# A change to a kernel

A Trainium2 kernel in Tile. Each change is traced through the code before it is run; then its result is given, and at the end why.

## The inputs

From the reference program:

~~~python
kernel_name = 'mk_recurrent_d1_jaxref_r4_19e06c'
def setup_inputs(seed: int=0):
    np.random.seed(seed)
    _w = jnp.asarray
    def _L0_attn_setup():
        import jax, jax.numpy as jnp
        import numpy as np
        EMBED_DIM = 256
        NUM_HEADS = 16
        CONTEXT = 250
        MAX_PERIOD = 10000.0
        HEAD_DIM = EMBED_DIM // NUM_HEADS
        def _apply_rope(q, k):
            B, H, T, D = q.shape
            ds = jnp.arange(D // 2, dtype=jnp.float32)
            freqs = jnp.exp(ds * (-np.log(MAX_PERIOD) * 2.0 / D))
            ts = jnp.arange(T, dtype=jnp.float32)
            ang = ts[:, None] * freqs[None, :]
            cos = jnp.cos(ang)
            sin = jnp.sin(ang)
            def rot(x):
                xr = x.reshape(B, H, T, D // 2, 2)
                xa, xb = (xr[..., 0], xr[..., 1])
                ya = xa * cos - xb * sin
                yb = xa * sin + xb * cos
                return jnp.stack([ya, yb], axis=-1).reshape(B, H, T, D)
            return (rot(q), rot(k))
        key = jax.random.key(seed)
        k1, k2, k3 = jax.random.split(key, 3)
        B, T = (2, 512)
        query = jax.random.normal(k1, (B, T, EMBED_DIM), jnp.float32)
        in_proj_w = jax.random.normal(k2, (3 * EMBED_DIM, EMBED_DIM), jnp.float32) * EMBED_DIM ** (-0.5)
        out_proj_w = jax.random.normal(k3, (EMBED_DIM, EMBED_DIM), jnp.float32) * EMBED_DIM ** (-0.5)
        return {'query': query, 'in_proj_w': in_proj_w, 'out_proj_w': out_proj_w}
    _L0_attn_in = _L0_attn_setup()
    def _L0_ffn_setup():
        import jax, jax.numpy as jnp
        import numpy as np
        import math
        D_IN = 256
        FEATURES = (1024, 1024, 256)
        BATCH, SEQ = (8, 512)
        def _conn_dense(kernel_bool, x):
            w = jnp.where(kernel_bool, jnp.float32(1.0), jnp.float32(-1.0))
            return x @ w
        key = jax.random.key(seed)
        kx, kk0, kk1, kk2 = jax.random.split(key, 4)
        x = jax.random.normal(kx, (BATCH, SEQ, D_IN), dtype=jnp.float32)
        k0 = jax.random.randint(kk0, (2 * D_IN, FEATURES[0]), 0, 2).astype(jnp.bool_)
        k1 = jax.random.randint(kk1, (FEATURES[0], FEATURES[1]), 0, 2).astype(jnp.bool_)
        k2 = jax.random.randint(kk2, (FEATURES[1], FEATURES[2]), 0, 2).astype(jnp.bool_)
        s0 = jnp.asarray(1.0 / math.sqrt(2 * D_IN), dtype=jnp.float32)
        s1 = jnp.asarray(1.0 / math.sqrt(FEATURES[0]), dtype=jnp.float32)
        s2 = jnp.asarray(1.0 / math.sqrt(FEATURES[1]), dtype=jnp.float32)
        return {'x': x, 'k0': k0, 'k1': k1, 'k2': k2, 's0': s0, 's1': s1, 's2': s2}
    _L0_ffn_in = _L0_ffn_setup()
    _d = {'L0_attn_query': _L0_attn_in['query'], 'L0_attn_in_proj_w': _L0_attn_in['in_proj_w'], 'L0_attn_out_proj_w': _L0_attn_in['out_proj_w'], 'L0_ffn_k0': _L0_ffn_in['k0'], 'L0_ffn_k1': _L0_ffn_in['k1'], 'L0_ffn_k2': _L0_ffn_in['k2'], 'L0_ffn_s0': _L0_ffn_in['s0'], 'L0_ffn_s1': _L0_ffn_in['s1'], 'L0_ffn_s2': _L0_ffn_in['s2']}
    _x0 = _d['L0_attn_query']
    _d['L0_attn_query'] = jax.random.normal(jax.random.fold_in(jax.random.key(seed), 1), (8, 512, 256), dtype=_x0.dtype)
    del _x0
    return _d
~~~

## The kernel

This version passes the check below.

~~~python
from contextlib import ExitStack
import concourse.bass as bass
import concourse.tile as tile
from concourse import mybir
from concourse.bass import ds, ts
from concourse.masks import make_identity
from concourse._compat import with_exitstack
F32 = mybir.dt.float32
U8 = mybir.dt.uint8
AF = mybir.ActivationFunctionType
ALU = mybir.AluOpType
HEADS = 16
CONTEXT = 250
MAX_PERIOD = 10000.0
EPS = 1e-5
MASKED = -1e30
@with_exitstack
def tile_attention_times_gated_ffn(
    ctx: ExitStack,
    tc: tile.TileContext,
    x: bass.AP,
    w_qkv: bass.AP,
    w_o: bass.AP,
    k0: bass.AP,
    k1: bass.AP,
    k2: bass.AP,
    s0: bass.AP,
    s1: bass.AP,
    s2: bass.AP,
    rope: bass.AP,
    out: bass.AP,
):
    nc = tc.nc
    P = 128
    B, T, E = x.shape
    H = HEADS
    D = E // H
    NT = T // P
    EC = E // P
    F0, F1 = k0.shape[1], k1.shape[1]
    NF0, NF1 = F0 // P, F1 // P
    WIN = 3 * P
    assert CONTEXT <= 2 * P and D == 16 and EC == 2 and NT == 4
    const = ctx.enter_context(tc.tile_pool(name="const", bufs=1))
    xpool = ctx.enter_context(tc.tile_pool(name="xpool", bufs=3))
    seq = ctx.enter_context(tc.tile_pool(name="seq", bufs=2))
    once = ctx.enter_context(tc.tile_pool(name="once", bufs=1))
    work = ctx.enter_context(tc.tile_pool(name="work", bufs=2))
    small = ctx.enter_context(tc.tile_pool(name="small", bufs=6))
    PSUM = bass.MemoryType.PSUM
    ps_s = ctx.enter_context(tc.tile_pool(name="ps_s", bufs=2, space=PSUM))
    ps_t = ctx.enter_context(tc.tile_pool(name="ps_t", bufs=2, space=PSUM))
    ps_o = ctx.enter_context(tc.tile_pool(name="ps_o", bufs=2, space=PSUM))
    ps_m = ctx.enter_context(tc.tile_pool(name="ps_m", bufs=2, space=PSUM))
    xs = {}
    def load_x(b):
        xs[b] = xpool.tile([P, NT, E], F32, tag="x", name=f"x_{b}")
        nc.sync.dma_start(xs[b], x[b].rearrange("(t p) e -> p t e", p=P))
    load_x(0)
    wqkv_sb = const.tile([P, EC, 3 * E], F32, name="wqkv_sb")
    nc.scalar.dma_start(wqkv_sb, w_qkv.rearrange("(c p) f -> p c f", p=P))
    rope_sb = const.tile([P, 2, NT, D], F32, name="rope_sb")
    for i in range(2):
        nc.sync.dma_start(rope_sb[:, i], rope[i].rearrange("(t p) d -> p t d", p=P))
    s_sb = const.tile([P, 3], F32, name="s_sb")
    for i, s in enumerate((s0, s1, s2)):
        nc.sync.dma_start(s_sb[:, i : i + 1], s.partition_broadcast(P))
    wo_sb = const.tile([P, EC, E], F32, name="wo_sb")
    nc.scalar.dma_start(wo_sb, w_o.rearrange("(c p) f -> p c f", p=P))
    raw = ctx.enter_context(ExitStack())
    raw_pool = raw.enter_context(tc.tile_pool(name="raw", bufs=1))
    kb0 = raw_pool.tile([P, 2 * EC, F0], U8, name="kb0")
    nc.scalar.dma_start(kb0, k0.rearrange("(c p) f -> p c f", p=P))
    kb1 = raw_pool.tile([P, NF0, F1], U8, name="kb1")
    nc.scalar.dma_start(kb1, k1.rearrange("(c p) f -> p c f", p=P))
    kb2 = raw_pool.tile([P, NF1, E], U8, name="kb2")
    nc.scalar.dma_start(kb2, k2.rearrange("(c p) f -> p c f", p=P))
    load_x(1)
    ident = const.tile([P, P], F32, name="ident")
    make_identity(nc, ident)
    mask = const.tile([P, WIN], F32, name="mask")
    nc.gpsimd.memset(mask, 0.0)
    nc.gpsimd.affine_select(
        out=mask, in_=mask, compare_op=ALU.is_ge, fill=MASKED,
        base=2 * P, pattern=[[-1, WIN]], channel_multiplier=1,
    )
    nc.gpsimd.affine_select(
        out=mask, in_=mask, compare_op=ALU.is_ge, fill=MASKED,
        base=CONTEXT - 1 - 2 * P, pattern=[[1, WIN]], channel_multiplier=-1,
    )
    minus_half = const.tile([P, NT], F32, name="minus_half")
    nc.gpsimd.memset(minus_half, -0.5)
    q_pads, v_pads = [], []
    for i in range(2):
        qp = const.tile([P, 2, E], F32, name=f"q_pad{i}")
        nc.vector.memset(qp, 0.0)
        q_pads.append(qp)
        vp = const.tile([P, NT, H, 2 * D], F32, name=f"v_pad{i}")
        nc.gpsimd.memset(vp, 1.0)
        v_pads.append(vp)
    w0_sb = const.tile([P, EC, F0], F32, name="w0_sb")
    w1_sb = const.tile([P, NF0, F1], F32, name="w1_sb")
    w2_sb = const.tile([P, NF1, E], F32, name="w2_sb")
    scales = const.tile([P, 3], F32, name="scales")
    def make_weights():
        nc.vector.tensor_tensor(w0_sb, kb0[:, :EC, :], kb0[:, EC:, :], ALU.subtract)
        for c in range(NF0):
            nc.gpsimd.tensor_scalar(w1_sb[:, c], kb1[:, c], 2.0, -1.0, ALU.mult, ALU.add)
        nc.gpsimd.tensor_scalar(w2_sb, kb2, 2.0, -1.0, ALU.mult, ALU.add)
        for i, by in enumerate((4.0, 2.0, -1.0)):
            nc.vector.tensor_scalar(
                scales[:, i : i + 1], s_sb[:, i : i + 1], by, None, ALU.mult
            )
    def prepare(b):
        st = {
            "xnT": seq.tile([P, EC, T], F32, tag="xnT", name=f"xnT_{b}"),
            "qT": seq.tile([P, 2, EC, T], F32, tag="qT", name=f"qT_{b}"),
            "kT": seq.tile([P, EC, T], F32, tag="kT", name=f"kT_{b}"),
            "v": v_pads[b % 2],
        }
        mv = small.tile([P, NT, 2], F32, tag="mv", name=f"mv_{b}")
        rstd = small.tile([P, NT], F32, tag="rstd", name=f"rstd_{b}")
        def stats():
            for t in range(NT):
                bn = small.tile([P, 6], F32, tag="bn", name=f"bn_{b}_{t}")
                nc.vector.bn_stats(bn, xs[b][:, t, :])
                nc.vector.bn_aggr(mv[:, t, :], bn)
            nc.vector.tensor_scalar(rstd, mv[:, :, 1], EPS, None, ALU.add)
            nc.gpsimd.tensor_tensor(rstd, rstd, minus_half, ALU.pow)
        def norm(t):
            xn = work.tile([P, E], F32, tag="xn", name=f"xn_{b}_{t}")
            nc.vector.tensor_scalar(
                xn, xs[b][:, t, :], mv[:, t, 0:1], rstd[:, t : t + 1],
                ALU.subtract, ALU.mult,
            )
            pt = ps_m.tile([P, EC, P], F32, tag="mm", name=f"xnT_ps_{b}_{t}")
            for c in range(EC):
                nc.tensor.transpose(pt[:, c, :], xn[:, ts(c, P)], ident)
            nc.scalar.copy(st["xnT"][:, :, ts(t, P)], pt)
        def qkv(t):
            qk = ps_m.tile([P, 2 * H, D], F32, tag="mm", name=f"qk_{b}_{t}")
            v = ps_m.tile([P, H, D], F32, tag="mm", name=f"v_{b}_{t}")
            for po, cols in ((qk, slice(0, 2 * E)), (v, slice(2 * E, 3 * E))):
                for c in range(EC):
                    nc.tensor.matmul(
                        po.rearrange("p h d -> p (h d)"),
                        st["xnT"][:, c, ts(t, P)],
                        wqkv_sb[:, c, cols],
                        start=(c == 0),
                        stop=(c == EC - 1),
                    )
            nc.scalar.copy(st["v"][:, t, :, 0:D], v)
            cos = rope_sb[:, 0, t : t + 1, :].to_broadcast([P, 2 * H, D])
            sin = rope_sb[:, 1, t : t + 1, :].to_broadcast([P, 2 * H, D])
            by_cos = work.tile([P, 2 * H, D], F32, tag="by_cos", name=f"by_cos_{b}_{t}")
            by_sin = work.tile([P, 2 * H, D], F32, tag="by_sin", name=f"by_sin_{b}_{t}")
            nc.vector.tensor_tensor(by_cos, qk, cos, ALU.mult)
            for i in range(2):
                nc.vector.tensor_tensor(
                    by_sin[:, :, i::2], qk[:, :, 1 - i :: 2], sin[:, :, i::2], ALU.mult
                )
            qp = q_pads[t % 2]
            for par in range(2):
                a, s = (
                    z[:, :H].rearrange("p (j two) d -> p j two d", two=2)[:, :, par]
                    for z in (by_cos, by_sin)
                )
                o = qp[:, par].rearrange("p (j two d) -> p j two d", two=2, d=D)
                nc.gpsimd.tensor_tensor(o[:, :, par], a, s, ALU.add)
            k = work.tile([P, H, D], F32, tag="k", name=f"k_{b}_{t}")
            nc.gpsimd.tensor_tensor(k, by_cos[:, H:], by_sin[:, H:], ALU.add)
            st["rot", t] = qp, k.rearrange("p h d -> p (h d)")
        def turn(t):
            qp, k = st.pop(("rot", t))
            pq = ps_m.tile([P, 2, EC, P], F32, tag="mm", name=f"qT_ps_{b}_{t}")
            for par in range(2):
                for c in range(EC):
                    nc.tensor.transpose(pq[:, par, c, :], qp[:, par, ts(c, P)], ident)
            for par in range(2):
                nc.scalar.copy(st["qT"][:, par, :, ts(t, P)], pq[:, par])
            pk = ps_m.tile([P, EC, P], F32, tag="mm", name=f"kT_ps_{b}_{t}")
            for c in range(EC):
                nc.tensor.transpose(pk[:, c, :], k[:, ts(c, P)], ident)
            nc.vector.tensor_copy(st["kT"][:, :, ts(t, P)], pk)
        units = [stats, lambda: norm(0)]
        for t in range(NT):
            if t + 1 < NT:
                units.append(lambda t=t: (norm(t + 1), qkv(t)))
            else:
                units.append(lambda t=t: qkv(t))
            units.append(lambda t=t: turn(t))
        return st, units
    def ffn(b, st):
        h1 = hpool.tile([P, NF0, T], F32, tag="h1", name=f"h1_{b}")
        h2 = hpool.tile([P, NF1, T], F32, tag="h2", name=f"h2_{b}")
        def layer(dst, src, w, nc_in, scale, f):
            ph = ps_m.tile([P, T], F32, tag="mm", name=f"h_ps_{b}_{f}")
            for c in range(nc_in):
                nc.tensor.matmul(
                    ph, w[:, c, ts(f, P)], src[:, c, :],
                    start=(c == 0), stop=(c == nc_in - 1),
                )
            nc.scalar.activation(dst[:, f, :], ph, AF.Relu, scale=scale)
        def last(t):
            if t == 0:
                st["gate"] = once.tile([P, NT, E], F32, tag="gate", name=f"gate_{b}")
            gate = st["gate"]
            pz = ps_m.tile([P, E], F32, tag="mm", name=f"z_ps_{b}_{t}")
            for c in range(NF1):
                nc.tensor.matmul(
                    pz, h2[:, c, ts(t, P)], w2_sb[:, c, :],
                    start=(c == 0), stop=(c == NF1 - 1),
                )
            den = work.tile([P, E], F32, tag="den", name=f"den_{b}_{t}")
            nc.scalar.activation(den, pz, AF.Exp, scale=scales[:, 2:3])
            z = work.tile([P, E], F32, tag="z", name=f"z_{b}_{t}")
            nc.vector.tensor_scalar(z, pz, s_sb[:, 2:3], None, ALU.mult)
            nc.gpsimd.tensor_scalar(den, den, 1.0, None, ALU.add)
            nc.vector.reciprocal(den, den)
            nc.gpsimd.tensor_tensor(gate[:, t, :], z, den, ALU.mult)
        units = []
        for f in range(NF0):
            units.append(
                lambda f=f: layer(h1, st["xnT"], w0_sb, EC, scales[:, 0:1], f)
            )
        for f in range(NF1):
            units.append(lambda f=f: layer(h2, h1, w1_sb, NF0, scales[:, 1:2], f))
        for t in range(NT):
            units.append(lambda t=t: last(t))
        return units
    pairs = [
        (8 * c + 2 * r + par, 8 * c + 2 * (r + 1) + par)
        for c in range(EC)
        for par in range(2)
        for r in (0, 2)
    ]
    def scores(b, st, t, h):
        j0 = max(0, t - 2)
        n = (t + 1 - j0) * P
        par, c, r = h % 2, h // 8, 32 * (h % 8 // 2)
        sc = ps_s.tile([P, WIN], F32, tag="sc", name=f"sc_{b}_{t}_{h}")
        nc.tensor.matmul(
            sc[:, :n],
            st["qT"][r : r + 32, par, c, ts(t, P)],
            st["kT"][r : r + 32, c, ds(j0 * P, n)],
            start=True,
            stop=True,
        )
        neg = probs.tile([P, WIN], F32, tag="neg", name=f"neg_{b}_{t}_{h}")
        low = small.tile([P, 1], F32, tag="low", name=f"low_{b}_{t}_{h}")
        nc.vector.tensor_tensor_reduce(
            out=neg[:, :n], in0=sc[:, :n], in1=mask[:, WIN - n :],
            scale=-(D ** -0.5), scalar=3e38, op0=ALU.add, op1=ALU.min, accum_out=low,
        )
        p = probs.tile([P, WIN], F32, tag="p", name=f"p_{b}_{t}_{h}")
        nc.scalar.activation(p[:, :n], neg[:, :n], AF.Exp, bias=low, scale=-1.0)
        return p
    def values(b, st, t, h, p, po):
        j0 = max(0, t - 2)
        nk = t + 1 - j0
        pt = ps_t.tile([P, 3, P], F32, tag="pt", name=f"pt_{b}_{t}_{h}")
        for j in range(nk):
            nc.tensor.transpose(pt[:, j, :], p[:, ts(j, P)], ident)
        pT = probs.tile([P, 3, P], F32, tag="pT", name=f"pT_{b}_{t}_{h}")
        if h % 4 < 2:
            nc.vector.tensor_copy(pT[:, :nk], pt[:, :nk])
        else:
            nc.scalar.copy(pT[:, :nk], pt[:, :nk])
        i = h % 4
        def weighted():
            for j in range(nk):
                nc.tensor.matmul(
                    po[32 * i : 32 * i + 32, h // 4, :],
                    st["v"][:, j0 + j, h, :],
                    pT[:, j, :],
                    start=(j == 0),
                    stop=(j == nk - 1),
                )
        return weighted
    def finish(b, st, t, po):
        oT = work.tile([P, 4, P], F32, tag="oT", name=f"oT_{b}_{t}")
        nc.scalar.copy(oT, po)
        def normalise():
            pn = ps_m.tile([P, H, 2 * D], F32, tag="mm", name=f"o_ps_{b}_{t}")
            for k in range(4):
                nc.tensor.transpose(
                    pn[:, 4 * k : 4 * k + 4, :].rearrange("p h d -> p (h d)"),
                    oT[:, k, :],
                    ident,
                )
            rs = small.tile([P, H, 1], F32, tag="rs", name=f"rs_{b}_{t}")
            nc.vector.reciprocal(rs, pn[:, :, D : D + 1])
            o = work.tile([P, H, D], F32, tag="o", name=f"o_{b}_{t}")
            nc.vector.tensor_tensor(
                o, pn[:, :, 0:D], rs.to_broadcast([P, H, D]), ALU.mult
            )
            st["o", t] = o.rearrange("p h d -> p (h d)")
        def turn():
            o = st.pop(("o", t))
            pn = ps_m.tile([P, EC, P], F32, tag="mm", name=f"on_ps_{b}_{t}")
            for c in range(EC):
                nc.tensor.transpose(pn[:, c, :], o[:, ts(c, P)], ident)
            onT = work.tile([P, EC, P], F32, tag="onT", name=f"onT_{b}_{t}")
            nc.vector.tensor_copy(onT, pn)
            st["onT", t] = onT
        def project():
            onT = st.pop(("onT", t))
            if t == 0:
                st["att"] = once.tile([P, NT, E], F32, tag="att", name=f"att_{b}")
            pp = ps_m.tile([P, E], F32, tag="mm", name=f"att_ps_{b}_{t}")
            for c in range(EC):
                nc.tensor.matmul(
                    pp, onT[:, c, :], wo_sb[:, c, :],
                    start=(c == 0), stop=(c == EC - 1),
                )
            nc.scalar.copy(st["att"][:, t, :], pp)
        return [normalise, turn, project]
    def combine(b, st, t):
        att = st["att"][:, t, :]
        nc.vector.tensor_tensor(att, att, st["gate"][:, t, :], ALU.mult)
        nc.gpsimd.tensor_tensor(att, att, xs[b][:, t, :], ALU.add)
        nc.sync.dma_start(out[b, ts(t, P), :], att)
    st, units = prepare(0)
    for u in units[:2]:
        u()
    make_weights()
    raw.close()
    probs = ctx.enter_context(tc.tile_pool(name="probs", bufs=3))
    hpool = ctx.enter_context(tc.tile_pool(name="hpool", bufs=1))
    for u in units[2:]:
        u()
    late = []
    for b in range(B):
        if b + 2 < B:
            load_x(b + 2)
        fillers = ffn(b, st)
        nxt = None
        if b + 1 < B:
            nxt, ahead = prepare(b + 1)
            gap = len(fillers) / len(ahead)
            for i, u in enumerate(ahead):
                fillers.insert(int(i * gap) + i, u)
        steps = [(t, pr) for t in range(NT) for pr in pairs]
        every = len(fillers) / len(steps)
        done = 0
        pending = None
        po = None
        for n, (t, pr) in enumerate(steps + [(None, None)]):
            if t is not None:
                if pr is pairs[0]:
                    po_now = ps_o.tile([P, 4, P], F32, tag="po", name=f"po_{b}_{t}")
                cur = (t, pr, [scores(b, st, t, h) for h in pr], po_now)
            else:
                cur = None
            if pending is not None:
                pt_, ppr, ps, ppo = pending
                weighted = [
                    values(b, st, pt_, h, p, ppo) for h, p in zip(ppr, ps, strict=True)
                ]
            if late:
                late.pop(0)()
            while done < len(fillers) and done < (n + 1) * every:
                fillers[done]()
                done += 1
            if pending is not None:
                for w in weighted:
                    w()
                if ppr is pairs[-1]:
                    late += finish(b, st, pt_, ppo)
            pending = cur
        late += [
            lambda b=b, st=st: [combine(b, st, t) for t in range(NT)]
        ]
        st = nxt
    for u in late:
        u()
def _rope(t, d):
    import numpy as np
    i = np.arange(d // 2, dtype=np.float32)
    freqs = np.exp(i * np.float32(-np.log(MAX_PERIOD) * 2.0 / d)).astype(np.float32)
    ang = np.arange(t, dtype=np.float32)[:, None] * freqs[None, :]
    cos, sin = np.cos(ang), np.sin(ang)
    both = np.stack([cos, cos], -1), np.stack([-sin, sin], -1)
    return np.stack([z.reshape(t, d) for z in both]).astype(np.float32)
def kernel(**inputs):
    import numpy as np
    import concourse.bacc as bacc
    from concourse.bass_utils import run_bass_kernel_spmd
    given = {k: np.asarray(v) for k, v in inputs.items()}
    x = given["L0_attn_query"]
    B, T, E = x.shape
    laid_out = {
        "x": x,
        "w_qkv": given["L0_attn_in_proj_w"].T,
        "w_o": given["L0_attn_out_proj_w"].T,
        "k0": given["L0_ffn_k0"],
        "k1": given["L0_ffn_k1"],
        "k2": given["L0_ffn_k2"],
        "s0": given["L0_ffn_s0"].reshape(1),
        "s1": given["L0_ffn_s1"].reshape(1),
        "s2": given["L0_ffn_s2"].reshape(1),
        "rope": _rope(T, E // HEADS),
    }
    nc = bacc.Bacc("TRN2", target_bir_lowering=False, num_devices=1)
    arrays, args = {}, []
    for name, a in laid_out.items():
        a = np.ascontiguousarray(a)
        arrays[f"in_{name}_dram"] = a
        args.append(
            nc.dram_tensor(
                f"in_{name}_dram", a.shape, mybir.dt.from_np(a.dtype), kind="ExternalInput"
            ).ap()
        )
    args.append(nc.dram_tensor("out_dram", (B, T, E), F32, kind="ExternalOutput").ap())
    with tile.TileContext(nc) as tc:
        tile_attention_times_gated_ffn(tc, *args)
    r = run_bass_kernel_spmd(nc, [arrays], core_ids=[0])
    return r.results[0]["out_dram"]
~~~

## The check

Each version is built for the chip and then run in the instruction-level simulator with its race detector on. The run must end, and the outputs must be finite and agree with the reference within bounds. A version can fail by a data race, a semaphore race, a deadlock, NaN or inf, wrong values, a read of memory that it has not written, or a refusal by the build. The simulator fills memory that was never written with NaN and refuses most reads of bytes that still belong to an earlier tile. Tile gives a tile its slot at its first write; tiles of one tag take their slots in the order in which the code first writes them, while other ready work may be reordered; a deadlock over slots is found when the kernel is built.

## Change 1, to the kernel above

~~~diff
--- before.py
+++ after.py
@@ -6,6 +6,7 @@
 from concourse.masks import make_identity
 from concourse._compat import with_exitstack
 F32 = mybir.dt.float32
+F32R = mybir.dt.float32r
 U8 = mybir.dt.uint8
 AF = mybir.ActivationFunctionType
 ALU = mybir.AluOpType
@@ -95,25 +96,41 @@
         qp = const.tile([P, 2, E], F32, name=f"q_pad{i}")
         nc.vector.memset(qp, 0.0)
         q_pads.append(qp)
-        vp = const.tile([P, NT, H, 2 * D], F32, name=f"v_pad{i}")
+        vp = const.tile([P, NT, H * (D + 1) + D], F32, name=f"v_pad{i}")
         nc.gpsimd.memset(vp, 1.0)
         v_pads.append(vp)
-    w0_sb = const.tile([P, EC, F0], F32, name="w0_sb")
-    w1_sb = const.tile([P, NF0, F1], F32, name="w1_sb")
-    w2_sb = const.tile([P, NF1, E], F32, name="w2_sb")
-    scales = const.tile([P, 3], F32, name="scales")
+    w0_sb = const.tile([P, EC, F0], F32R, name="w0_sb")
+    w1_sb = const.tile([P, NF0, F1], F32R, name="w1_sb")
+    w2_sb = const.tile([P, NF1, E], F32R, name="w2_sb")
+    sgn = const.tile([P, 3], F32, name="sgn")
+    sgn2 = const.tile([P, 3], F32, name="sgn2")
+    sgnn = const.tile([P, 3], F32, name="sgnn")
+    scales = const.tile([P, 2], F32, name="scales")
     def make_weights():
-        nc.vector.tensor_tensor(w0_sb, kb0[:, :EC, :], kb0[:, EC:, :], ALU.subtract)
+        nc.vector.tensor_scalar(sgn2, s_sb, 0.0, None, ALU.is_gt)
+        nc.vector.tensor_scalar(sgnn, s_sb, 0.0, None, ALU.is_lt)
+        nc.vector.tensor_tensor(sgn, sgn2, sgnn, ALU.subtract)
+        nc.vector.tensor_scalar(sgn2, sgn, 2.0, None, ALU.mult)
+        nc.vector.tensor_scalar(sgnn, sgn, -1.0, None, ALU.mult)
+        w0_raw = raw_pool.tile([P, EC, F0], F32, name="w0_raw")
+        nc.vector.tensor_tensor(w0_raw, kb0[:, :EC, :], kb0[:, EC:, :], ALU.subtract)
+        nc.vector.tensor_scalar(w0_sb, w0_raw, sgn[:, 0:1], None, ALU.mult)
         for c in range(NF0):
-            nc.gpsimd.tensor_scalar(w1_sb[:, c], kb1[:, c], 2.0, -1.0, ALU.mult, ALU.add)
+            nc.gpsimd.tensor_scalar(
+                w1_sb[:, c], kb1[:, c], sgn2[:, 1:2], sgnn[:, 1:2], ALU.mult, ALU.add
+            )
         nc.gpsimd.tensor_scalar(w2_sb, kb2, 2.0, -1.0, ALU.mult, ALU.add)
-        for i, by in enumerate((4.0, 2.0, -1.0)):
-            nc.vector.tensor_scalar(
-                scales[:, i : i + 1], s_sb[:, i : i + 1], by, None, ALU.mult
-            )
+        mag = small.tile([P, 3], F32, name="mag")
+        nc.vector.tensor_tensor(mag, s_sb, sgn, ALU.mult)
+        nc.vector.tensor_scalar(
+            mag[:, 0:1], mag[:, 0:1], 8.0, mag[:, 1:2], ALU.mult, ALU.mult
+        )
+        nc.vector.tensor_tensor(scales[:, 0:1], mag[:, 0:1], s_sb[:, 2:3], ALU.mult)
+        nc.vector.tensor_scalar(scales[:, 1:2], scales[:, 0:1], -1.0, None, ALU.mult)
     def prepare(b):
         st = {
-            "xnT": seq.tile([P, EC, T], F32, tag="xnT", name=f"xnT_{b}"),
+            "xh": seq.tile([P, EC, T], F32R, tag="xh", name=f"xh_{b}"),
+            "xl": seq.tile([P, EC, T], F32R, tag="xl", name=f"xl_{b}"),
             "qT": seq.tile([P, 2, EC, T], F32, tag="qT", name=f"qT_{b}"),
             "kT": seq.tile([P, EC, T], F32, tag="kT", name=f"kT_{b}"),
             "v": v_pads[b % 2],
@@ -136,20 +153,29 @@
             pt = ps_m.tile([P, EC, P], F32, tag="mm", name=f"xnT_ps_{b}_{t}")
             for c in range(EC):
                 nc.tensor.transpose(pt[:, c, :], xn[:, ts(c, P)], ident)
-            nc.scalar.copy(st["xnT"][:, :, ts(t, P)], pt)
+            hi = st["xh"][:, :, ts(t, P)]
+            nc.scalar.copy(hi, pt)
+            xnT = work.tile([P, EC, P], F32, tag="xnT", name=f"xnT_{b}_{t}")
+            nc.vector.tensor_copy(xnT, pt)
+            st["xnT", t] = xnT
+            nc.vector.tensor_tensor(
+                st["xl"][:, :, ts(t, P)], pt, hi.bitcast(F32), ALU.subtract
+            )
         def qkv(t):
             qk = ps_m.tile([P, 2 * H, D], F32, tag="mm", name=f"qk_{b}_{t}")
             v = ps_m.tile([P, H, D], F32, tag="mm", name=f"v_{b}_{t}")
+            xnT = st.pop(("xnT", t))
             for po, cols in ((qk, slice(0, 2 * E)), (v, slice(2 * E, 3 * E))):
                 for c in range(EC):
                     nc.tensor.matmul(
                         po.rearrange("p h d -> p (h d)"),
-                        st["xnT"][:, c, ts(t, P)],
+                        xnT[:, c, :],
                         wqkv_sb[:, c, cols],
                         start=(c == 0),
                         stop=(c == EC - 1),
                     )
-            nc.scalar.copy(st["v"][:, t, :, 0:D], v)
+            vs = st["v"][:, t, : H * (D + 1)].rearrange("p (h d) -> p h d", d=D + 1)
+            nc.scalar.copy(vs[:, :, 0:D], v)
             cos = rope_sb[:, 0, t : t + 1, :].to_broadcast([P, 2 * H, D])
             sin = rope_sb[:, 1, t : t + 1, :].to_broadcast([P, 2 * H, D])
             by_cos = work.tile([P, 2 * H, D], F32, tag="by_cos", name=f"by_cos_{b}_{t}")
@@ -190,43 +216,64 @@
                 units.append(lambda t=t: qkv(t))
             units.append(lambda t=t: turn(t))
         return st, units
+    TH = T // 2
     def ffn(b, st):
-        h1 = hpool.tile([P, NF0, T], F32, tag="h1", name=f"h1_{b}")
-        h2 = hpool.tile([P, NF1, T], F32, tag="h2", name=f"h2_{b}")
-        def layer(dst, src, w, nc_in, scale, f):
-            ph = ps_m.tile([P, T], F32, tag="mm", name=f"h_ps_{b}_{f}")
+        hs = {}
+        def layer(name, src, w, nc_in, half, f):
+            if f == 0:
+                hs[name] = [
+                    hpool.tile(
+                        [P, NF0, TH], F32R, tag=f"{name}{p}", name=f"{name}{p}_{b}_{half}"
+                    )
+                    for p in "hl"
+                ]
+            ph = ps_m.tile([P, TH], F32, tag="mm", name=f"h_ps_{b}_{f}")
             for c in range(nc_in):
-                nc.tensor.matmul(
-                    ph, w[:, c, ts(f, P)], src[:, c, :],
-                    start=(c == 0), stop=(c == nc_in - 1),
-                )
-            nc.scalar.activation(dst[:, f, :], ph, AF.Relu, scale=scale)
+                for i in range(2):
+                    nc.tensor.matmul(
+                        ph, w[:, c, ts(f, P)], src(i, c),
+                        start=(c == 0 and i == 0), stop=(c == nc_in - 1 and i == 1),
+                    )
+            hi, lo = (d[:, f, :] for d in hs[name])
+            nc.scalar.activation(hi, ph, AF.Relu)
+            nc.vector.scalar_tensor_tensor(
+                lo, ph, 0.0, hi.bitcast(F32), ALU.max, ALU.subtract
+            )
         def last(t):
             if t == 0:
                 st["gate"] = once.tile([P, NT, E], F32, tag="gate", name=f"gate_{b}")
             gate = st["gate"]
             pz = ps_m.tile([P, E], F32, tag="mm", name=f"z_ps_{b}_{t}")
             for c in range(NF1):
-                nc.tensor.matmul(
-                    pz, h2[:, c, ts(t, P)], w2_sb[:, c, :],
-                    start=(c == 0), stop=(c == NF1 - 1),
-                )
+                for i, part in enumerate(hs["h2"]):
+                    nc.tensor.matmul(
+                        pz, part[:, c, ts(t % 2, P)], w2_sb[:, c, :],
+                        start=(c == 0 and i == 0), stop=(c == NF1 - 1 and i == 1),
+                    )
             den = work.tile([P, E], F32, tag="den", name=f"den_{b}_{t}")
-            nc.scalar.activation(den, pz, AF.Exp, scale=scales[:, 2:3])
+            nc.scalar.activation(den, pz, AF.Exp, scale=scales[:, 1:2])
             z = work.tile([P, E], F32, tag="z", name=f"z_{b}_{t}")
-            nc.vector.tensor_scalar(z, pz, s_sb[:, 2:3], None, ALU.mult)
+            nc.vector.tensor_scalar(z, pz, scales[:, 0:1], None, ALU.mult)
             nc.gpsimd.tensor_scalar(den, den, 1.0, None, ALU.add)
             nc.vector.reciprocal(den, den)
             nc.gpsimd.tensor_tensor(gate[:, t, :], z, den, ALU.mult)
         units = []
-        for f in range(NF0):
-            units.append(
-                lambda f=f: layer(h1, st["xnT"], w0_sb, EC, scales[:, 0:1], f)
-            )
-        for f in range(NF1):
-            units.append(lambda f=f: layer(h2, h1, w1_sb, NF0, scales[:, 1:2], f))
-        for t in range(NT):
-            units.append(lambda t=t: last(t))
+        for half in range(2):
+            xs_ = st["xh"], st["xl"]
+            for f in range(NF0):
+                units.append(
+                    lambda f=f, half=half: layer(
+                        "h1", lambda i, c: xs_[i][:, c, ts(half, TH)], w0_sb, EC, half, f
+                    )
+                )
+            for f in range(NF1):
+                units.append(
+                    lambda f=f, half=half: layer(
+                        "h2", lambda i, c: hs["h1"][i][:, c, :], w1_sb, NF0, half, f
+                    )
+                )
+            for t in range(2 * half, 2 * half + 2):
+                units.append(lambda t=t: last(t))
         return units
     pairs = [
         (8 * c + 2 * r + par, 8 * c + 2 * (r + 1) + par)
@@ -271,7 +318,7 @@
             for j in range(nk):
                 nc.tensor.matmul(
                     po[32 * i : 32 * i + 32, h // 4, :],
-                    st["v"][:, j0 + j, h, :],
+                    st["v"][:, j0 + j, ds(h * (D + 1), 2 * D)],
                     pT[:, j, :],
                     start=(j == 0),
                     stop=(j == nk - 1),
~~~

### Trace

1. Hunks in order.
 - `F32R` is added.
 - Each `v_pad` becomes [128, 4, 288] instead of [128, 4, 16, 32].
 - `w0_sb`, `w1_sb`, `w2_sb` become F32R; `sgn`, `sgn2`, `sgnn` are new; `scales` has 2 columns.
 - `make_weights` folds signs into the weights, with `w0_raw` in `raw_pool` and `mag` in `small`.
 - `st["xnT"]` gives way to `xh`/`xl` (F32R, `seq`) and a per-t `xnT` in `work`.
 - `qkv` reads that `xnT` and writes v at stride 17.
 - `ffn` runs in two halves of 256 tokens, with tags `h1h`, `h1l`, `h2h`, `h2l` in `hpool`.
 - `last` uses both parts and one folded scale.
 - `values` reads `ds(h * (D + 1), 2 * D)`.

2. Packed values. `vs` is columns 0..271 as 16 groups of 17, and the copy writes the first 16 of each. Column 17h+16 keeps 1.0 from `nc.gpsimd.memset(vp, 1.0)`. Head 0 reads 0..31: v in 0..15, the one at 16, then head 1's v in 17..31. Head 7 reads 119..150. Head 15 reads 255..286, inside 288, with ones from 271 on. Do the foreign columns matter? They land in po rows 17..31 of each group, and `normalise` reads only `pn[:, :, 0:D]` and `pn[:, :, D : D + 1]`. They are finite and ignored. Offsets are multiples of 4 bytes, so alignment holds.

3. Algebra. Before, h1 = relu(4 s0 w0·x), h2 = relu(2 s1 w1·h1), z = s2 w2·h2. Now h1' = relu(sign(s0) w0·x), so h1 = 4|s0| h1'. `w1_sb` is k·2sign − sign = sign(2k − 1), so h2 = 8|s0||s1| h2'. `mag[:, 0:1]` becomes |s0|·8·|s1|, then is multiplied by `s_sb[:, 2:3]`. That is the z scale, and its negation feeds Exp. For these inputs it is 8·0.0442·0.03125·0.03125 ≈ 3.45e-4, against pz of order 1e4: z of a few units, and no overflow. `sgn2` is read by the subtract before it is rewritten with 2·sgn. The in-place `mag` operation has its scalar in another column.

4. Split accuracy. `hi` is stored through an F32R output; `lo` is `pt - hi.bitcast(F32)` or max(ph, 0) − hi, reading back the stored value. Both parts multiply weights of −1, 0 or 1, which reduced precision holds exactly. The sum hi + lo therefore restores the value to the accuracy of two parts. Were the store not to round, `lo` would be zero and the error would be that of one reduced-precision pass; the Trainium skill does not give that format's width. Attention still uses full F32 `xnT` and `wqkv_sb`.

5. Operand rules. In all FFN matmuls both sides are F32R: `w`/`src(i, c)` and `part`/`w2_sb`. The F32R weights are written by instructions whose output is F32R. ph is F32 [128, 256], 1 KiB and within one bank. `scalar_tensor_tensor` takes ph from PSUM and hi from SBUF; the xl subtract takes pt and hi likewise. That respects the Trainium skill's PSUM page: at most one PSUM tensor input per VectorE instruction. GpSimd reads kb1 and scalars in SBUF only, and the two pointer scalars share F32. Nothing is written narrow into PSUM.

6. Accumulation. For NF0 inputs, start is true only at c=0, i=0 and stop only at c=7, i=1; the middle pair c=4 has neither. The first layer ends at c=1, i=1. Each group has its own `mm` tile in a full bank, so no other start clears its bits.

7. Late binding. The inner lambda `lambda i, c: xs_[i][:, c, ts(half, TH)]` is made inside the call of the outer one, whose default fixes half: columns 0..255, then 256..511. `hs["h1"]` is looked up when called, after h1 of the same half was placed. `last(0)` and `last(1)` use `ts(0, P)` and `ts(1, P)` of half 0; `last(2)` and `last(3)` use the same columns of half 1's tiles. All 8 f rows are written before any read over c.

8. Slots. `hpool` has one slot per tag. The `h1h` tile of half 1 is first written after half 0's h2 layers have read the old one; `h2h` of half 1 comes after `last(1)`. `work` `xnT` has two slots: norm(0), norm(1), qkv(0), norm(2), qkv(1). At norm(2), tile 0's last reader qkv(0) is already emitted. Does a `mm` cycle arise? The hi, xnT and xl readers of pt depend on nothing in a later `mm` tile, so each slot drains.

9. The gate, one slot, is now written earlier. There are 36 FFN fillers plus 10 ahead units, 46 over 32 steps, about 1.44 each. `last(0)` is FFN unit 16, near filler 21, so about n=14. The prior batch's late list is normalise, turn, project, combine, popped at n=0..3. Its combine precedes `last(0)`, so no wait runs backward. At n=31 all 46 fillers are emitted, before the next batch needs them. Insertion positions int(3.6 i)+i rise with i and keep norm, qkv, turn in order.

10. Space in bytes per partition, rounding to 32. Const: 6144+512+32+2048+512+1536+32+4096+9216+8192+32768+8192+128 = 73408. xpool 12288, seq 2·20480 = 40960, once 8192, work 2·13312 = 26624, small 6·224 = 1344, probs 13824, hpool 4·8192 = 32768. The total is 209408. The Trainium skill's SBUF page gives about 208 KiB usable, leaving about 3,400. The raw phase holds 14336+8192 = 22528, less than the 46592 of probs plus hpool that follow. It fits, though narrowly.

11. `w0_raw` is made and consumed before `raw.close()`, and later tiles on those bytes are ordered by Tile's tracking. The eight PSUM slots are unchanged.

12. Weighing: no certain fault was found. The residual risks are an unseen builder rule on F32R writers, notably GpSimd, and the margin of about 3,400 bytes. The riskiest new access is head 15's overlapping read, closed by the width `H * (D + 1) + D` = 288 against its last column 286. The forecast is a pass.

Verdict before the run: it passes the check (chance of passing: 82 in 100).

### Result

The version passed the check. It also gave the right result on a Trainium2 chip.

## Why change 1 passed

A near version deadlocked:

~~~text
DeadlockException: Deadlock detected!
Tile x_3_2014 (needed by I-2015, InstDMACopy from kernel.py::59) is waiting for a slot of tag 'x' of pool 'xpool' (bufs=3); all of that tag's slots are held by x_0_85, x_1_107, x_2_332.
Tile xh_1_334 (needed by I-443, InstTensorCopy from kernel.py::157) is waiting for a slot of tag 'xh' of pool 'once' (bufs=1); all of that tag's slots are held by xh_0_139.
Tile xn_2_0_2138 (needed by I-2139, InstTensorScalarPtr from kernel.py::149) is waiting for a slot of tag 'xn' of pool 'work' (bufs=2); all of that tag's slots are held by xn_1_2_910, xn_1_3_1247.
[cut]
~~~

From that version to this one:

~~~diff
--- before.py
+++ after.py
@@ -97,5 +97,5 @@
         nc.vector.memset(qp, 0.0)
         q_pads.append(qp)
-        vp = const.tile([P, NT, H, 2 * D], F32, name=f"v_pad{i}")
+        vp = const.tile([P, NT, H * (D + 1) + D], F32, name=f"v_pad{i}")
         nc.gpsimd.memset(vp, 1.0)
         v_pads.append(vp)
@@ -130,6 +130,6 @@
     def prepare(b):
         st = {
-            "xh": once.tile([P, EC, T], F32R, tag="xh", name=f"xh_{b}"),
-            "xl": once.tile([P, EC, T], F32R, tag="xl", name=f"xl_{b}"),
+            "xh": seq.tile([P, EC, T], F32R, tag="xh", name=f"xh_{b}"),
+            "xl": seq.tile([P, EC, T], F32R, tag="xl", name=f"xl_{b}"),
             "qT": seq.tile([P, 2, EC, T], F32, tag="qT", name=f"qT_{b}"),
             "kT": seq.tile([P, EC, T], F32, tag="kT", name=f"kT_{b}"),
@@ -175,5 +175,6 @@
                         stop=(c == EC - 1),
                     )
-            nc.scalar.copy(st["v"][:, t, :, 0:D], v)
+            vs = st["v"][:, t, : H * (D + 1)].rearrange("p (h d) -> p h d", d=D + 1)
+            nc.scalar.copy(vs[:, :, 0:D], v)
             cos = rope_sb[:, 0, t : t + 1, :].to_broadcast([P, 2 * H, D])
             sin = rope_sb[:, 1, t : t + 1, :].to_broadcast([P, 2 * H, D])
@@ -318,5 +319,5 @@
                 nc.tensor.matmul(
                     po[32 * i : 32 * i + 32, h // 4, :],
-                    st["v"][:, j0 + j, h, :],
+                    st["v"][:, j0 + j, ds(h * (D + 1), 2 * D)],
                     pT[:, j, :],
                     start=(j == 0),
~~~

The place most open to a break is the slot count of `xh` and `xl`. `prepare(b + 1)` is interleaved into the fillers of `ffn(b, st)`: norm(0) of the next batch is filler 4, while the half-1 `h1` layers, FFN units 18 to 25, still read the current `xh` and `xl`. Both batches must be live, and `"xh": seq.tile(...)` with `bufs=2` allows that. The slot for `xh_2` is wanted only in the next batch's loop, after every `ffn(0)` reader is emitted.

With `once` (`bufs=1`) the message shows `xh_1_334` waiting on `xh_0_139`. The likely cycle: the blocked copy keeps its `mm` tile, later norms or layers need `mm` slots in order, and the half-1 layers that would free `xh_0` come behind them. The `x` and `xn` lines are likely consequences. The rule is the given one on first-write order within a tag, with the message naming the held slot.

The extra slots cost 8192 bytes per partition. Packing the two `v_pad` tiles from 8192 to 4608 bytes each returns 7168. The counted total is 209408 of about 208 KiB; with the old width it would be 216576, over the limit (not run). `ds(h * (D + 1), 2 * D)` ends at column 286 of 288, and the foreign rows are copied and transposed but never used in the output.

The trace in hindsight. The forecast was right. Steps 8 and 9 came nearest to the deciding point: they cleared `xnT`, `mm`, `hpool` and the gate, but never counted the `xh`/`xl` slots across batches, which is what the near version broke. Step 12 named head 15's read as the riskiest new access instead. Step 10 recounts correctly to 209408, with about 3,400 spare, and that space is what makes two slots affordable. No step states a falsehood. Step 4 left the F32R width open and step 12 an unseen rule on F32R writers, GpSimd among them; the build, the simulator pass and the correct chip result show that the accuracy suffices and the writers are accepted for this kernel and these inputs, and that the tiles fit; they do not give the width.

To carry over. When work for the next batch is interleaved with the current batch's, check for each tile shared by both that the next batch's first write does not precede the current one's last read with a single slot, and add up the bytes that the second slot costs.
